# A change to a kernel

A Trainium2 kernel in Tile for eight cores. Each change is traced through the code before it is run; then its result is given, and at the end why.

## The inputs

From the reference program:

~~~python
kernel_name = 'mk_xattn_ffn_d2_seqx_r4_b1f57e'
~~~

The reference program's inputs, by name, type and shape, before any split over the cores:

~~~text
x: bfloat16 [16, 128, 256]
ctx_1024: bfloat16 [16, 128, 256]
L0_xattn_Wq: bfloat16 [256, 256]
L0_xattn_Wkv: bfloat16 [256, 512]
L0_xattn_Wout: bfloat16 [256, 256]
L0_ffn_clip_x: bfloat16 [1]
L0_ffn_clip_down: bfloat16 [1]
L0_ffn_w_gate: bfloat16 [704, 256]
L0_ffn_w_up: bfloat16 [704, 256]
L0_ffn_w_down: bfloat16 [256, 704]
L1_xattn_igate_kernel: bfloat16 [768, 4]
L1_xattn_igate_bias: bfloat16 [4]
L1_xattn_fgate_kernel: bfloat16 [768, 4]
L1_xattn_fgate_bias: bfloat16 [4]
L1_xattn_rms_scale: bfloat16 [64]
L1_ffn_gate_w: bfloat16 [256, 8]
L1_ffn_w1: bfloat16 [8, 256, 1024]
L1_ffn_w3: bfloat16 [8, 256, 1024]
L1_ffn_w2: bfloat16 [8, 1024, 256]
~~~

## The kernel

This version passes the check below. Parts that the changes do not touch are left out, as marked.

~~~python
from contextlib import ExitStack
from concourse import bass, mybir
import concourse.tile as tile
from concourse.dve_ops import TENSOR_MUL_SAT
from concourse.kernels.custom_comms.operand import DstId, remote_transfer
from concourse.libnrt import TRN2_NUM_CORES_PER_NODE, PhysicalAddress, get_dma_mask_from_physical, logical_to_physical_core_id
F32 = mybir.dt.float32
BF = mybir.dt.bfloat16
F16 = mybir.dt.float16
I32 = mybir.dt.int32
U32 = mybir.dt.uint32
ACT = mybir.ActivationFunctionType
ALU = mybir.AluOpType
AX = mybir.AxisListType
P = 128
# ... lines 16 to 29 left out
def _body(tc, nc, ins, outs, st):
    V, S, G, T, SY = nc.vector, nc.scalar, nc.gpsimd, nc.tensor, nc.sync
    big = st.enter_context(tc.sbuf_pool(name="big", bufs=1))
    kp = st.enter_context(tc.sbuf_pool(name="kp", bufs=1))
    sm = st.enter_context(tc.sbuf_pool(name="sm", bufs=1))
    front = ExitStack()
    con = front.enter_context(tc.sbuf_pool(name="con", bufs=1))
    wk = front.enter_context(tc.sbuf_pool(name="wk", bufs=2))
    x_d, c_d = ins["x"], ins["ctx_1024"]
    out = outs[0]
    slots = {}
    consts = {}
    def const(en, v):
        if (en, v) not in consts:
            r = en.alloc_register(f"c{v}")
            en.reg_mov(r, v)
            consts[en, v] = r
        return consts[en, v]
    S.preload_act_table_set("natural_log_exp_and_others")
# ... lines 49 to 51 left out
    S.dma_start(out=cx[:], in_=c_d.rearrange("b p d -> p b d"))
# ... lines 53 to 68 left out
    SY.dma_start(out=clip[:, 0:1], in_=ins["L0_ffn_clip_x"][:].unsqueeze(0).to_broadcast([P, 1]))
    SY.dma_start(out=clip[:, 1:2], in_=ins["L0_ffn_clip_down"][:].unsqueeze(0).to_broadcast([P, 1]))
# ... lines 71 to 74 left out
    for i, nm in enumerate(("L1_xattn_igate_bias", "L1_xattn_fgate_bias")):
        for b in range(2):
            SY.dma_start(out=gb[4 * b : 4 * b + 4, i : i + 1], in_=ins[nm][:].unsqueeze(1))
    rms = con.tile([P, 64], BF, name="rms")
    SY.dma_start(out=rms[:], in_=ins["L1_xattn_rms_scale"][:].unsqueeze(0).to_broadcast([P, 64]))
    gw = con.tile([P, 2, 8], BF, name="gw")
    SY.dma_start(out=gw[:], in_=ins["L1_ffn_gate_w"].rearrange("(k p) e -> p k e", p=P))
    moe_w = []
    for e in range(8):
        moe_w.append((
# ... lines 85 to 89 left out
    for e in range(8):
        moe_q.append((moe_w[e][0], ins["L1_ffn_w1"][e].rearrange("(k p) f -> p k f", p=P)))
        moe_q.append((moe_w[e][1], ins["L1_ffn_w3"][e].rearrange("(k p) f -> p k f", p=P)))
        moe_q.append((moe_w[e][2], ins["L1_ffn_w2"][e].rearrange("(c p) d -> p c d", p=P)))
    last = [None]
    def moe_load(n, after=None):
        for _ in range(min(n, len(moe_q))):
            t, src = moe_q.pop(0)
            d = SY.dma_start(out=t[:], in_=src)
            if after is not None:
                tc.add_manual_dep(d.ins, after.ins.name, mybir.DependencyInfo(mybir.DependencyClass.Sync, mybir.DependencyReason.DATA), reason="pace")
                after = None
            elif last[0] is not None:
# ... lines 103 to 105 left out
    zer = kp.tile([P, 512], BF, name="zer")
    V.memset(zer[:], 0.0)
    idb = kp.tile([P, P], BF, name="idb")
    G.memset(idb[:], 0.0)
    G.affine_select(out=idb[:], in_=idb[:], pattern=[[-1, P]], compare_op=ALU.not_equal, fill=1.0, base=0, channel_multiplier=1)
    idh = con.tile([P, P], F16, name="idh")
    G.tensor_copy(idh[:], idb[:])
# ... lines 113 to 116 left out
        G.affine_select(out=evn[r, 0:1], in_=evn[r, 0:1], pattern=[[0, 1]], compare_op=ALU.is_ge, fill=0.0, base=15, channel_multiplier=-1)
        G.affine_select(out=evn[r, 1:2], in_=evn[r, 1:2], pattern=[[0, 1]], compare_op=ALU.is_ge, fill=0.0, base=-16, channel_multiplier=1)
    oh32 = con.tile([P, 8], BF, name="oh32")
    G.memset(oh32[:], 0.0)
    for q in range(4):
        r = slice(32 * q, 32 * q + 32)
        G.affine_select(out=oh32[r], in_=oh32[r], pattern=[[1, 8]], compare_op=ALU.not_equal, fill=1.0, base=0, channel_multiplier=-1)
    vau = con.tile([P, 2, 16, 17], F16, name="vau")
    G.memset(vau[:, :, :, 16:17], 1.0)
    mneg = []
    for q in range(4):
        t = con.tile([P, 2, 32], BF, name=f"mneg{q}")
        G.memset(t[:], 0.0)
        mneg.append(t)
    ones = con.tile([P, P], BF, name="ones")
    V.memset(ones[:], 1.0)
    onef = con.tile([P, P], F32, name="onef")
    V.memset(onef[:], 1.0)
    noh = con.tile([40, 8], BF, name="noh")
    G.tensor_scalar(out=noh[:], in0=oh32[0:40], scalar1=-1.0, scalar2=None, op0=ALU.mult)
    M2 = con.tile([40, P], BF, name="M2")
    G.memset(M2[:], 0.0)
    A2 = con.tile([40, P], BF, name="A2")
    G.memset(A2[:], 0.0)
    tri = con.tile([P, P], BF, name="tri")
    G.affine_select(out=tri[:], in_=ones[:], pattern=[[1, P]], compare_op=ALU.is_gt, fill=0.0, base=0, channel_multiplier=-1)
    neg = con.tile([P, 4, P], BF, name="neg")
    G.affine_select(out=neg[:], in_=zer[:].rearrange("p (a b) -> p a b", a=4), pattern=[[0, 4], [1, P]], compare_op=ALU.is_ge, fill=-1e30, base=0, channel_multiplier=-1)
    ioti = con.tile([P, 256], I32, name="ioti")
    G.iota(ioti[:], pattern=[[1, 256]], base=0, channel_multiplier=0)
    iob = kp.tile([P, 256], BF, name="iob")
    G.tensor_copy(iob[:], ioti[:])
    io8 = con.tile([P, 8], F32, name="io8")
# ... lines 150 to 157 stand in the diff
        G.memset(t[64:128, 5:6], 1.0)
        wm.append(t)
    ln_t = {}
    def ln_bn(xin, b, tag):
        if tag not in ln_t:
            ln_t[tag] = (sm.tile([P, 2, 6], F32, name=f"st6{tag}"), sm.tile([P, 2, 2], F32, name=f"mv{tag}"), sm.tile([P, 2, 1], F32, name=f"lv{tag}"), sm.tile([P, 2, 1], F32, name=f"rs{tag}"))
        V.bn_stats(ln_t[tag][0][:, b], xin(b))
    def ln_ag(b, tag):
        V.bn_aggr(ln_t[tag][1][:, b], ln_t[tag][0][:, b])
    def ln_stats(xin, b, tag):
        ln_bn(xin, b, tag)
        ln_ag(b, tag)
    def ln_eps(bs, tag):
        st6, mv, lv, rs = ln_t[tag]
        V.tensor_scalar(out=lv[:, bs], in0=mv[:, bs, 1:2], scalar1=1e-5, scalar2=None, op0=ALU.add)
    def ln_rstd(bs, tag):
        st6, mv, lv, rs = ln_t[tag]
        S.activation(lv[:, bs], lv[:, bs], ACT.Ln)
        S.activation(rs[:, bs], lv[:, bs], ACT.Exp, scale=-0.5)
    def ln_apply(xin, dst, b, tag):
        st6, mv, lv, rs = ln_t[tag]
        V.tensor_scalar(out=dst[:, b], in0=xin(b), scalar1=mv[:, b, 0:1], scalar2=rs[:, b], op0=ALU.subtract, op1=ALU.mult)
    wT, sws, ivs, q16s = [], [], [], []
    for i in range(2):
        wT.append(con.tile([P, 2, 704], BF, name=f"wT{i}"))
        sws.append(sm.tile([P, 6], F32, name=f"sw{i}"))
        ivs.append(sm.tile([P, 6], F32, name=f"iv{i}"))
        q16s.append(con.tile([P, 6, 256], F16, name=f"q16{i}", tag=f"q16{i}"))
    dmx = sm.tile([P, 2], F32, name="dmx")
    dsc = sm.tile([P, 2], F32, name="dsc")
    div = sm.tile([P, 2], F32, name="div")
    d16 = con.tile([P, 2, 704], F16, name="d16", tag="d16")
    wdT = con.tile([P, 6, 256], BF, name="wdT")
    def w_reduce(i, part):
        lo, hi, n_p = ((0, 2, P), (2, 4, P), (4, 5, P), (5, 6, 64))[part]
        V.tensor_reduce(out=wm[i][:n_p, lo:hi], in_=wnat[i][:n_p, lo:hi], axis=AX.X, op=ALU.max, apply_absolute_value=True)
    def w_scale(i):
        V.tensor_scalar(out=sws[i][:], in0=wm[i][:], scalar1=1.0 / 127.0, scalar2=None, op0=ALU.mult)
        V.reciprocal(ivs[i][:], sws[i][:])
        for c in range(6):
            n_p = P if c < 5 else 64
            G.tensor_scalar(out=q16s[i][:n_p, c], in0=wnat[i][:n_p, c], scalar1=ivs[i][:n_p, c : c + 1], scalar2=R16, op0=ALU.mult, op1=ALU.add)
    def w_int(i):
        V.tensor_scalar(out=wnat[i][:, 0:5], in0=q16s[i][:, 0:5], scalar1=R16, scalar2=127.0, op0=ALU.subtract, op1=ALU.min)
        V.tensor_scalar(out=wnat[i][0:64, 5], in0=q16s[i][0:64, 5], scalar1=R16, scalar2=127.0, op0=ALU.subtract, op1=ALU.min)
    def d_reduce(k):
        V.tensor_reduce(out=dmx[:, k : k + 1], in_=wdn[:, k], axis=AX.X, op=ALU.max, apply_absolute_value=True)
    def d_scale():
        V.tensor_scalar(out=dsc[:], in0=dmx[:], scalar1=1.0 / 127.0, scalar2=None, op0=ALU.mult)
        V.reciprocal(div[:], dsc[:])
        for k in range(2):
            G.tensor_scalar(out=d16[:, k], in0=wdn[:, k], scalar1=div[:, k : k + 1], scalar2=R16, op0=ALU.mult, op1=ALU.add)
    def d_int():
        for k in range(2):
            V.tensor_scalar(out=wdn[:, k], in0=d16[:, k], scalar1=R16, scalar2=dsc[:, k : k + 1], op0=ALU.subtract, op1=ALU.mult)
    EN = mybir.EngineType
    cur = [None]
    def small(shape, dt, name):
        return cur[0].tile(shape, dt, name=name, tag="sml", bufs=2)
    def one(shape, dt, name):
        return cur[0].tile(shape, dt, name=name, tag="one", bufs=5)
# ... lines 219 to 224 left out
    def transposed(src, idt, dt, name, engines, by="k", alloc=one, out_dt=None):
        dst = [con.tile([P, 2, P], out_dt or dt, name=f"{name}{h}") for h in range(2)]
        for h in range(2):
            pt = alloc([P, 2, P], dt, f"p{name}{h}")
            for g in range(2):
                k, b = (h, g) if by == "k" else (g, h)
                T.transpose(pt[:, g], src[:, b, k * P : k * P + P], idt[:])
            engines[h](dst[h][:], pt[:])
# ... lines 233 to 235 left out
    def w_transpose(i, k):
        pt = one([P, 704], BF, "ptw")
        for c in range(6):
            n_p = P if c < 5 else 64
            T.transpose(pt[:, c * P : c * P + n_p], wnat[i][:n_p, c, k * P : k * P + P], idb[:n_p, :n_p])
        S.activation(wT[i][:, k], pt[:], ACT.Identity)
    def d_transpose(g):
        pt = one([P, 3, 256], BF, "ptd")
        for c3 in range(3):
            c = 3 * g + c3
            n_p = P if c < 5 else 64
            for k in range(2):
                T.transpose(pt[:n_p, c3, k * P : k * P + P], wdn[:, k, c * P : c * P + n_p], idb[:])
        if g == 0:
            S.activation(wdT[:, 0:3], pt[:], ACT.Identity)
        else:
            S.activation(wdT[:, 3:5], pt[:, 0:2], ACT.Identity)
            S.activation(wdT[0:64, 5], pt[0:64, 2], ACT.Identity)
    dum[0] = st.enter_context(tc.psum_pool(name="psD", bufs=1)).tile([P, 512], F32, name="dum")
    psA = ExitStack()
    cur[0] = psA.enter_context(tc.psum_pool(name="psA", bufs=1))
    ordered = ExitStack()
    ordered.enter_context(tc.manual_schedule(engines={EN.PE, EN.DVE, EN.Activation}))
    if True:
        for en, vals in ((T, (1, 2, 128)), (V, (1, 2, 128, 256)), (S, (1, 2, 128, 256))):
            for v in vals:
                const(en, v)
        warm(5)
        xb = lambda b: x[:, b]
        xn = con.tile([P, 2, 256], F16, name="xn")
# ... lines 266 to 268 left out
        cxT = transposed(cx, idb, BF, "cxT", (act_copy, V.tensor_copy))
        ln_rstd(slice(0, 2), "a")
        warm(2)
        kT = [con.tile([P, 2, 256], F16, name=f"kT{par}") for par in range(2)]
# ... lines 273 to 275 left out
        for t in range(2):
# ... lines 277 to 280 left out
            if t == 0:
                for par in range(2):
                    S.activation(kT[par][:, t], pk[:], ACT.Copy, scale=evn[:, par : par + 1])
        xnT = transposed(xn, idh, F16, "xnT", (V.tensor_copy, act_copy))
        for par in range(2):
            V.tensor_scalar(out=kT[par][:, 1], in0=pks[1][:], scalar1=evn[:, par : par + 1], scalar2=None, op0=ALU.mult)
        qT = [con.tile([P, 256], F16, name=f"qT{t}") for t in range(2)]
# ... lines 288 to 292 left out
        def v_proj(b):
            pv = small([P, 256], F32, "pv")
# ... lines 295 to 300 left out
        def s_unit(b, g):
# ... lines 302 to 307 left out
            V.tensor_reduce(out=mneg[2 * b + g // 2][:, g % 2, 0:4], in_=ps_s[:], axis=AX.X, op=ALU.max, negate=True)
        def m_unit(b, u, cp):
            pm = small([P, P], BF, "pm")
            r2 = slice(64 * u, 64 * u + 64)
            T.transpose(pm[r2, :], mneg[2 * b + u][:].rearrange("p a c -> p (a c)"), idb[:])
            mT = wk.tile([P, P], BF, name="mT")
            cp(mT[r2, :], pm[r2, :])
            return mT
        class Unit:
            def __init__(self, b, g):
                self.b, self.r = slice(b * P, b * P + P), slice(32 * g, 32 * g + 32)
                self.ps = one([P, 4, P], F32, "ps_t")
                self.at = wk.tile([P, 4, P], F16, name="at", bufs=4)
            def score(self, c):
                t, par = c // 2, c % 2
                T.matmul(self.ps[:, c], lhsT=kT[par][self.r, t, self.b], rhs=qT[t][self.r, self.b], start=(c == 0), stop=False, skip_group_check=True)
            def shift(self, c, mT):
                T.matmul(self.ps[:, c], lhsT=oh32[self.r, c : c + 1].to_broadcast([32, P]), rhs=mT[self.r, :], start=False, stop=(c == 3), skip_group_check=True)
            def exp(self):
                S.activation(self.at[:], self.ps[:], ACT.Exp, scale=0.25)
# ... lines 328 to 335 left out
        def av_unit(b, g, at):
            if g == 0:
                po_t[b] = small([P, 16, 17], F32, "po")
# ... lines 339 to 341 left out
        def o_norm(b):
            po = po_t[b]
            rc = sm.tile([P, 16, 1], F32, name=f"rc{b}")
            V.reciprocal(rc[:], po[:, :, 16:17])
            ob = wk.tile([P, 16, 16], F16, name="ob")
            V.tensor_tensor(out=ob[:], in0=po[:, :, 0:16], in1=rc[:].to_broadcast([P, 16, 16]), op=ALU.mult)
            return ob
        def o_T(b, ob, cp):
            pt = small([P, 2, P], F16, "pto")
            oT = con.tile([P, 2, P], F16, name=f"oT{b}")
            for k in range(2):
                T.transpose(pt[:, k], ob[:].rearrange("p h d -> p (h d)")[:, k * P : k * P + P], idh[:])
            cp(oT[:], pt[:])
            return oT
        def o_proj(b, oT):
            pw = small([P, 256], F32, "pw")
            for k in range(2):
                T.matmul(pw[:], lhsT=oT[:, k], rhs=wo[:, k], start=(k == 0), stop=(k == 1))
            V.tensor_tensor(out=x1[b][:], in0=x[:, b], in1=pw[:], op=ALU.add)
# ... lines 361 to 363 left out
        def extremes(b):
            V.tensor_reduce(out=ext[:, b, 0:1], in_=x1[b][:], axis=AX.X, op=ALU.max)
            V.tensor_reduce(out=ext[:, b, 1:2], in_=x1[b][:], axis=AX.X, op=ALU.min)
# ... lines 367 to 437 left out
        V.tensor_scalar(out=ext[:, 1], in0=ext[:, 1], scalar1=mvb[:, 1, 0:1], scalar2=rsb[:, 1], op0=ALU.subtract, op1=ALU.mult)
        V.tensor_reduce(out=ext[:, 0, 0:1], in_=h0[:, 0], axis=AX.X, op=ALU.max, apply_absolute_value=True)
        hm1 = sm.tile([P, 1], F32, name="hm01")
        V.tensor_reduce(out=hm1[:], in_=ext[:].rearrange("p a b -> p (a b)")[:, 0:4], axis=AX.X, op=ALU.max, apply_absolute_value=True)
# ... lines 442 to 457 left out
        pr0 = small([1, P], F32, "pr")
        T.transpose(pr0[:], hm1[:], idf[:])
        lm0 = sm.tile([1, 1], F32, name="lm0")
        V.tensor_reduce(out=lm0[:], in_=pr0[:], axis=AX.X, op=ALU.max)
        gcx = sm.tile([40, P], F32, name="gcx")
        S.activation(gcx[:], pgx[:], ACT.Identity, bias=gbf[:])
        tc.keep_in_program_order(S.preload_act_table_set("silu_and_others"))
        V.tensor_scalar(out=sg[:], in0=sg[:], scalar1=1.0, scalar2=None, op0=ALU.add)
        V.reciprocal(sg[:], sg[:])
        for which in range(2):
            G.tensor_scalar(out=sgr[:, which], in0=onef[0:1, :], scalar1=sg[0:1, which : which + 1], scalar2=1.0 / 127.0, op0=ALU.mult, op1=ALU.mult)
# ... lines 469 to 477 left out
        def exchange(lm, which):
# ... lines 479 to 483 left out
            pg = small([P, 8], F32, "pg")
            T.matmul(pg[:], lhsT=sgr[:, which], rhs=gm[:], start=True, stop=True)
            s = sm.tile([P, 1], F32, name=f"s{which}")
            r = V.tensor_reduce(out=s[:], in_=pg[:], axis=AX.X, op=ALU.max)
# ... lines 488 to 492 left out
        xq = wk.tile([P, 2, 256], F16, name="xq16")
        sgu = sm.tile([P, 2, 6], F32, name="sgu")
        warm(3)
        V.tensor_scalar(out=xq[:], in0=h0[:], scalar1=ix[:], scalar2=R16, op0=ALU.mult, op1=ALU.add)
        V.tensor_scalar(out=xq[:], in0=xq[:], scalar1=R16 - 128.0, scalar2=R16 + 127.0, op0=ALU.max, op1=ALU.min)
        xqT = transposed(
            xq, idh, F16, "xqT",
            (lambda o, i: V.tensor_scalar(out=o, in0=i, scalar1=R16, scalar2=None, op0=ALU.subtract), lambda o, i: S.activation(o, i, ACT.Copy, bias=-R16)),
            out_dt=BF,
        )
        for i in range(2):
            V.tensor_scalar(out=sgu[:, i], in0=sws[i][:], scalar1=sx[:], scalar2=None, op0=ALU.mult)
# ... lines 505 to 507 left out
        for c in range(6):
            n_p = P if c < 5 else 64
            pgu = one([P, 2, 256], F32, "pgu")
            ga = wk.tile([P, 256], F32, name="ga")
            for i in range(2):
                for k in range(2):
                    T.matmul(pgu[:n_p, i], lhsT=wT[i][:, k, c * P : c * P + n_p], rhs=flat(xqT[k]), start=(k == 0), stop=(k == 1))
            S.activation(ga[:n_p], pgu[:n_p, 0], ACT.Silu, scale=sgu[:n_p, 0, c : c + 1])
            V.tensor_tensor(out=hh[:n_p, c], in0=ga[:n_p], in1=pgu[:n_p, 1], op=ALU.mult)
            if c != 1:
                q = max(c - 1, 0)
                V.tensor_reduce(out=hmc[:, q : q + 1], in_=hh[:, q], axis=AX.X, op=ALU.max, apply_absolute_value=True)
        V.tensor_reduce(out=hmc[:64, 5:6], in_=hh[:64, 5], axis=AX.X, op=ALU.max, apply_absolute_value=True)
        hm2 = sm.tile([P, 1], F32, name="hm2")
        V.tensor_tensor_reduce(out=hmc[:], in0=hmc[:], in1=sgu[:, 1], scale=1.0, scalar=0.0, op0=ALU.mult, op1=ALU.max, accum_out=hm2[:])
        warm(3)
        pr1 = small([1, P], F32, "pr")
        T.transpose(pr1[:], hm2[:], idf[:])
        lm1 = sm.tile([1, 1], F32, name="lm1")
        V.tensor_reduce(out=lm1[:], in_=pr1[:], axis=AX.X, op=ALU.max)
        d_int()
        warm(1)
        d_transpose(0)
        d_transpose(1)
        warm(4)
        rm1 = con.tile([P, 64], F32, name="rm1")
        G.tensor_scalar(out=rm1[:], in0=rms[:], scalar1=1.0, scalar2=None, op0=ALU.add)
        cau = con.tile([P, 2, 4, P], F16, name="cau")
        cxh = cx[:].rearrange("p b (h d) -> p b h d", d=64)
        G.tensor_copy(cau[:, :, :, 0:64], cxh)
        for b in range(2):
# ... lines 539 to 546 stand in the diff
        for k in range(2):
            T.matmul(pgs[:], lhsT=oneh[:].to_broadcast([P, P]), rhs=gw[:, k], start=(k == 0), stop=(k == 1))
        ngs = sm.tile([P, 8], F32, name="ngs")
        S.activation(ngs[:], pgs[:], ACT.Copy, scale=-1.0)
        sh, ih = exchange(lm1, 1)
        hA = con.tile([P, 3, 256], F16, name="hA", tag="q160")
        hB = con.tile([P, 3, 256], F16, name="hB", tag="d16")
        hq = con.tile([P, 6, 256], BF, name="hq", tag="q161")
        shu = sm.tile([P, 6], F32, name="shu")
        x2 = [con.tile([P, 256], F32, name=f"x2{b}") for b in range(2)]
        x2b = lambda b: x2[b][:]
        V.tensor_scalar(out=shu[:], in0=sgu[:, 1], scalar1=ih[:], scalar2=None, op0=ALU.mult)
        warm(6)
        for c in range(3):
            S.activation(hA[:, c], hh[:, c], ACT.Copy, scale=shu[:, c : c + 1], bias=R16)
        tc.keep_in_program_order(S.preload_act_table_set("natural_log_exp_and_others"))
        for c in range(3, 6):
            n_p = P if c < 5 else 64
            V.tensor_scalar(out=hB[:n_p, c - 3], in0=hh[:n_p, c], scalar1=shu[:n_p, c : c + 1], scalar2=R16, op0=ALU.mult, op1=ALU.add)
        cuts = ((hB[:, 0:2], hq[:, 3:5]), (hB[0:64, 2], hq[0:64, 5]))
        for t, o in cuts:
            V.tensor_scalar(out=t, in0=t, scalar1=R16 - 128.0, scalar2=R16 + 127.0, op0=ALU.max, op1=ALU.min)
        for t, o in cuts:
            V.tensor_scalar(out=o, in0=t, scalar1=R16, scalar2=None, op0=ALU.subtract)
        V.tensor_scalar(out=hA[:], in0=hA[:], scalar1=R16 - 128.0, scalar2=R16 + 127.0, op0=ALU.max, op1=ALU.min)
        V.tensor_scalar(out=hq[:, 0:3], in0=hA[:], scalar1=R16, scalar2=None, op0=ALU.subtract)
        pd = [one([P, 256], F32, "pd") for b in range(2)]
        for b, half in ((0, (3, 4, 5)), (1, (3, 4, 5)), (0, (0, 1, 2)), (1, (0, 1, 2))):
            for c in half:
                n_p = P if c < 5 else 64
                T.matmul(pd[b][:], lhsT=hq[:n_p, c, b * P : b * P + P], rhs=wdT[:n_p, c], start=(c == 3), stop=(c == 2))
# ... lines 578 to 584 left out
        qn = con.tile([P, 2, 256], F16, name="qn")
        for b in range(2):
            V.scalar_tensor_tensor(out=x2[b][:], in0=pd[b][:], scalar=sh[:], in1=x1[b][:], op0=ALU.mult, op1=ALU.add)
# ... lines 588 to 590 left out
        pgt = small([40, P], F32, "pgt")
        T.matmul(pgt[:], lhsT=idf[0:40, 0:40], rhs=gcx[:], start=True, stop=False)
        pD = [one([P, 4, P], F32, f"pD{b}") for b in range(2)]
        for b in range(2):
            T.matmul(pD[b][:], lhsT=idb[:], rhs=neg[:], start=True, stop=False, skip_group_check=True)
        qnT = [con.tile([P, 2, P], F16, name=f"qnT{b}") for b in range(2)]
        warm(4)
        for b in range(2):
            pt = small([P, 2, P], F16, "pqn") if b == 0 else one([P, 2, P], F16, "pqn")
            for k in range(2):
                T.transpose(pt[:, k], qn[:, b, k * P : k * P + P], idh[:])
            (V.tensor_copy if b == 0 else act_copy)(qnT[b][:], pt[:])
# ... lines 603 to 617 left out
        V.tensor_scalar(out=lf[:], in0=pgt[0:8], scalar1=0.0, scalar2=None, op0=ALU.min)
# ... lines 619 to 621 left out
        V.tensor_tensor(out=lf[:], in0=lf[:], in1=ab[:], op=ALU.subtract)
        Cc = sm.tile([8, P], F32, name="Cc")
        V.tensor_tensor_scan(out=Cc[:], data0=one8[:], data1=lf[:], initial=0.0, op0=ALU.mult, op1=ALU.add)
        aa = sm.tile([8, P], F32, name="aa")
        V.tensor_tensor(out=aa[:], in0=ig[:], in1=Cc[:], op=ALU.subtract)
        MM = sm.tile([8, P], F32, name="MM")
        V.tensor_tensor_scan(out=MM[:], data0=aa[:], data1=aa[:], initial=-3e38, op0=ALU.max, op1=ALU.max)
        G.tensor_copy(A2[0:8, :], aa[:])
        G.tensor_tensor(out=A2[32:40, :], in0=aa[:], in1=A2[0:8, :], op=ALU.subtract)
        warm(9)
        V.tensor_copy(M2[0:8, :], MM[:])
        V.tensor_tensor(out=M2[32:40, :], in0=MM[:], in1=M2[0:8, :], op=ALU.subtract)
        mt = sm.tile([8, P], F32, name="mt")
        V.tensor_tensor(out=mt[:], in0=Cc[:], in1=MM[:], op=ALU.add)
# ... lines 636 to 638 left out
        V.scalar_tensor_tensor(out=nmc[:], in0=mvc[:, :, 0:1], scalar=-1.0, in1=rsc[:], op0=ALU.mult, op1=ALU.mult)
# ... lines 640 to 642 left out
        for t, by in ((ngr, rsc), (ngm, nmc)):
            for b in range(2):
                G.tensor_scalar(out=t[:, b], in0=ngs[:], scalar1=by[:, b], scalar2=None, op0=ALU.mult)
        dT = [con.tile([P, 4, P], F32, name=f"dT{b}") for b in range(2)]
        for b in range(2):
            T.matmul(pD[b][:], lhsT=A2[:], rhs=oh32[0:40, 4 * b : 4 * b + 4].unsqueeze(2).to_broadcast([40, 4, P]), start=False, stop=False, skip_group_check=True)
            for h in range(4):
                bh = 4 * b + h
                T.matmul(pD[b][:, h], lhsT=noh[:, bh : bh + 1].to_broadcast([40, P]), rhs=M2[:], start=False, stop=(h == 3), skip_group_check=True)
            S.activation(dT[b][:], pD[b][:], ACT.Exp)
        pT = small([P, 8], F32, "pT")
# ... lines 654 to 657 left out
        cT = [[con.tile([P, 2, P], F16, name=f"cT{b}{par}") for par in range(2)] for b in range(2)]
        pc = [one([P, 4, P], F32, f"pc{b}") for b in range(2)]
        pnn = [small([P, 4], F32, "pnn") for b in range(2)]
        x3 = [kp.tile([P, 256], F32, name=f"x3{b}") for b in range(2)]
        x3b = lambda b: x3[b][:]
        sq = [wk.tile([P, 4, 64], F32, name=f"sq{b}", bufs=1) for b in range(2)]
        tt = [wk.tile([P, 4, 64], F32, name=f"tt{b}", bufs=1) for b in range(2)]
# ... lines 665 to 668 left out
        for b in range(2):
            for par in range(2):
                V.scalar_tensor_tensor(out=cT[b][par][:], in0=pS[par][:, b], scalar=0.125, in1=dT[b][:].rearrange("p (k r) t -> p k r t", r=2)[:, :, par], op0=ALU.mult, op1=ALU.mult)
# ... lines 672 to 677 left out
        V.tensor_scalar(out=em[:], in0=em[:], scalar1=1e-6, scalar2=None, op0=ALU.add)
        for b in range(2):
            V.scalar_tensor_tensor(out=nn[:, b], in0=pnn[b][:], scalar=1e-6, in1=em[:, b], op0=ALU.add, op1=ALU.max)
            V.tensor_reduce(out=ms[b][:], in_=sq[b][:], axis=AX.X, op=ALU.add)
            V.scalar_tensor_tensor(out=n2[:, b], in0=nn[:, b], scalar=64e-6, in1=nn[:, b], op0=ALU.mult, op1=ALU.mult)
            V.tensor_tensor(out=ms[b][:], in0=ms[b][:], in1=n2[:, b], op=ALU.add)
            S.activation(ms[b][:], ms[b][:], ACT.Ln, scale=1.0 / 64.0)
            S.activation(cf[b][:], ms[b][:], ACT.Exp, scale=-0.5)
        def x3_mul(b):
            V.tensor_tensor(out=tt[b][:], in0=pc[b][:, :, 64:128], in1=cf[b][:].unsqueeze(2).to_broadcast([P, 4, 64]), op=ALU.mult)
        warm(10)
        xs = con.tile([P, 2, 256], F16, name="xs")
        yT = [con.tile([P, 2, P], F16, name=f"yT{b}") for b in range(2)]
        pl = [None, None]
        for b in range(2):
            x3_mul(b)
            V.tensor_tensor(out=x3[b][:], in0=tt[b][:].rearrange("p h d -> p (h d)"), in1=x2[b][:], op=ALU.add)
            S.activation(xs[:, b], x3[b][:], ACT.Identity, scale=rsc[:, b], bias=nmc[:, b])
        ln_bn(x3b, 0, "d")
        for b in range(2):
            pt = one([P, 2, P], F16, f"pyT{b}")
            for k in range(2):
                T.transpose(pt[:, k], xs[:, b, k * P : k * P + P], idh[:])
            (V.tensor_copy if b == 0 else act_copy)(yT[b][:], pt[:])
# ... lines 702 to 710 left out
        ix8 = sm.tile([P, 2, 8], U32, name="ix8")
        V.tensor_tensor(out=zb[:, 0], in0=ngm[:, 0], in1=pl[0][:], op=ALU.add)
        ln_ag(1, "d")
        V.scalar_tensor_tensor(out=z[:, 0], in0=ngr[:, 0], scalar=mvd[:, 0, 0:1], in1=zb[:, 0], op0=ALU.mult, op1=ALU.add)
        ln_eps(slice(0, 2), "d")
        ln_rstd(slice(0, 2), "d")
        V.max(out=mx8[:, 0], in_=z[:, 0])
        V.max_index(out=ix8[:, 0], in_max=mx8[:, 0], in_values=z[:, 0])
        V.tensor_tensor(out=zb[:, 1], in0=ngm[:, 1], in1=pl[1][:], op=ALU.add)
        V.scalar_tensor_tensor(out=z[:, 1], in0=ngr[:, 1], scalar=mvd[:, 1, 0:1], in1=zb[:, 1], op0=ALU.mult, op1=ALU.add)
        V.max(out=mx8[:, 1], in_=z[:, 1])
        V.max_index(out=ix8[:, 1], in_max=mx8[:, 1], in_values=z[:, 1])
        nmr = sm.tile([P, 2, 1], F32, name="nmr")
        rr = sm.tile([P, 2, 1], F32, name="rr")
        G.tensor_scalar(out=nmr[:], in0=mvd[:, :, 0:1], scalar1=-1.0, scalar2=None, op0=ALU.mult)
        G.tensor_tensor(out=nmr[:], in0=nmr[:], in1=rsd[:], op=ALU.mult)
        G.tensor_tensor(out=rr[:], in0=rsd[:], in1=isc[:], op=ALU.mult)
        y = kp.tile([P, 2, 256], F16, name="y")
        for b in range(2):
            S.activation(y[:, b], x3[b][:], ACT.Identity, scale=rsd[:, b], bias=nmr[:, b])
        ixf = sm.tile([P, 2, 2], F32, name="ixf")
        V.tensor_copy(ixf[:], ix8[:, :, 0:2])
        oh = sm.tile([P, 2, 2, 8], F32, name="oh")
        V.tensor_tensor(out=oh[:], in0=io8[:].unsqueeze(1).unsqueeze(1).to_broadcast([P, 2, 2, 8]), in1=ixf[:].unsqueeze(3).to_broadcast([P, 2, 2, 8]), op=ALU.is_equal)
        mk = sm.tile([P, 2, 8], BF, name="mk")
        V.tensor_tensor(out=mk[:], in0=oh[:, :, 0], in1=oh[:, :, 1], op=ALU.add)
        dl = sm.tile([P, 2, 1], F32, name="dl")
        V.tensor_tensor(out=dl[:], in0=mx8[:, :, 1:2], in1=mx8[:, :, 0:1], op=ALU.subtract)
        V.tensor_tensor(out=dl[:], in0=dl[:], in1=rr[:], op=ALU.mult)
        S.activation(dl[:], dl[:], ACT.Exp)
# ... lines 741 to 754 stand in the diff
        T.matmul(pp[:, 1], lhsT=ones[:], rhs=mk[:, 0], start=False, stop=True)
        T.matmul(dum[0][:, 256:512], lhsT=idf[:], rhs=x3[1][:], start=False, stop=False, skip_group_check=True)
# ... lines 757 to 785 stand in the diff
    ps = st.enter_context(tc.psum_pool(name="ps2", bufs=1))
    if True:
        acc = dum[0][:].rearrange("p (b d) -> p b d", b=2)
        lastsel = [None]
        def select(e, en=G):
            Se = kp.tile([P, 2, 256], BF, name="Se", bufs=4)
            for b in range(2):
# ... lines 793 to 799 stand in the diff
            return pg
        def gathered(e, pg):
            yg = kp.tile([P, 2, 256], BF, name="yg", bufs=2)
            V.tensor_copy(yg[:].shape_from_register(rv["n"][e]), pg[:].shape_from_register(rv["n"][e]))
            return yg
        def turn(e, Se):
            pt = ps.tile([P, 512], F32, name="pst", bufs=1)
            pb = pt[:, 0:256].bitcast(BF).rearrange("p (s b t) -> p s b t", s=2, b=2)
            for sb in range(2):
                for b in range(2):
                    T.matmul(pt[:, 256 + sb : 257 + sb], lhsT=Se[:, b, sb * P : sb * P + P], rhs=wh[:, b, e : e + 1], start=(b == 0), stop=(b == 1))
# ... lines 811 to 823 stand in the diff
            pa = [ps.tile([P, 2, 256], F32, name=f"pa{i}", bufs=2) for i in range(2)]
            for i in range(2):
                for ch in range(2):
                    c = 2 * cp + ch
                    for k in range(2):
                        T.matmul(pa[i][:, ch].shape_from_register(rt["n"][e]), lhsT=moe_w[e][i][:, k, c * P : c * P + P], rhs=yg[:, k].shape_from_register(rt["n"][e]), start=(k == 0), stop=(k == 1))
            sl = wk.tile([P, 2, 256], BF, name="sl")
            S.activation(sl[:].shape_from_register(ra["n"][e]), pa[0][:].shape_from_register(ra["n"][e]), ACT.Silu)
            V.custom_op(
                TENSOR_MUL_SAT,
                out=hT[:, 2 * cp : 2 * cp + 2, 0:255].shape_from_register(rv["n"][e]),
                in0=pa[1][:, :, 0:255].shape_from_register(rv["n"][e]),
                in1=sl[:, :, 0:255].shape_from_register(rv["n"][e]),
                s0=3.38e38,
# ... lines 838 to 889 stand in the diff
            if 0 < e < 5:
                Ses[e + 3] = select(e + 3)
            if e == 4:
                for t in (every, hT7):
                    d = G.memset(t[:], 0.0)
                    tc.add_manual_dep(d.ins, lastsel[0].ins.name, mybir.DependencyInfo(mybir.DependencyClass.NoSync, mybir.DependencyReason.DATA), reason="order")
            if 0 < e < 7:
# ... lines 897 to 923 stand in the diff
    with tc.collective(replica_groups=RG, shared_outs=[every[:]], sems=7) as cc:
        for arm in tc.SwitchCoreId([mybir.EngineType.Pool, mybir.EngineType.SP, mybir.EngineType.Activation], n=ARMS):
            me, to, masks = route(arm)
            if me == 0:
                cc.wait_entry_barrier(synchronizes=[every[:]])
                for r in range(7, 0, -1):
                    cc.wait_inc(cc.sems[r - 1], masks[r].bit_count(), acquire=[every[:, r - 1]])
                for r in (0, 7, 6, 5, 4, 3, 2, 1):
                    en = (S, SY)[r % 2]
                    en.dma_start(out=out[2 * r : 2 * r + 2].rearrange("b p d -> p b d"), in_=every[:, r - 1].rearrange("p (b d) -> p b d", b=2) if r else yo[:])
            else:
                pa = PhysicalAddress.from_phys(to)
                cc.remote_dma_fused([
                    remote_transfer(
                        dst_ids=[DstId(rid=pa.rid, pnc=pa.pnc)],
                        dma_engine_mask=masks[me],
                        remote_sem=cc.sems[me - 1].sem,
                        src=yo[:].rearrange("p b d -> p (b d)"),
                        dst=every[:, me - 1],
                    )
                ])
~~~

## The check

Each version is built for the chip and then run in the instruction-level simulator with its race detector on. The run must end, and the outputs must be finite and agree with the reference within bounds. A version can fail by a data race, a semaphore race, a deadlock, NaN or inf, wrong values, a read of memory that it has not written, or a refusal by the build. The simulator fills memory that was never written with NaN and refuses most reads of bytes that still belong to an earlier tile. Tile gives a tile its slot at its first write; tiles of one tag take their slots in the order in which the code first writes them, while other ready work may be reordered; a deadlock over slots is found when the kernel is built.

## Change 1, to the kernel above

~~~diff
--- before.py
+++ after.py
@@ -150,8 +150,12 @@
     G.tensor_copy(io8[:], ioti[:, 0:8])
     idf = kp.tile([P, P], F32, name="idf")
     G.tensor_copy(idf[:], idb[:])
-    ots = [kp.tile([P, 2, 256], BF, name=f"ot{q}") for q in range(2)]
-    ST1 = [kp.tile([P, 2, P], BF, name=f"ST1{e}") for e in range(8)]
+    iog = kp.tile([P, 512], F16, name="iog")
+    for h in range(2):
+        G.tensor_scalar(out=iog[:, 256 * h : 256 * h + 256], in0=ioti[:], scalar1=256 * h, scalar2=None, op0=ALU.add)
+    otG = kp.tile([P, 2, 768], BF, name="otG")
+    ST1 = kp.tile([P, 2, P], BF, name="ST1")
+    op8 = sm.tile([P, 8], F32, name="op8")
     wm = []
     for i in range(2):
         t = sm.tile([P, 6], F32, name=f"wmx{i}")
@@ -539,8 +543,8 @@
             G.tensor_tensor(out=cau[:, b, :, 64:128], in0=cxh[:, b], in1=rm1[:].unsqueeze(1).to_broadcast([P, 4, 64]), op=ALU.mult)
         one8 = sm.tile([8, P], F32, name="one8")
         G.memset(one8[:], 1.0)
-        for t in ots + ST1:
-            G.memset(t[:], 0.0)
+        for t, v in ((otG, 0.0), (ST1, 0.0), (op8, 1.0)):
+            G.memset(t[:], v)
         oneh = sm.tile([P, 1], F16, name="oneh")
         G.memset(oneh[:], 1.0)
         pgs = small([P, 8], F32, "pgs")
@@ -741,14 +745,16 @@
         S.activation(dl[:], dl[:], ACT.Identity, bias=1.0)
         ohd = sm.tile([P, 2, 8], F32, name="ohd")
         G.tensor_tensor(out=ohd[:], in0=oh[:, :, 0], in1=oh[:, :, 1], op=ALU.subtract)
-        tc.keep_in_program_order(S.preload_act_table_set("silu_and_others"))
         warm(4)
         T.matmul(dum[0][:, 0:256], lhsT=idf[:], rhs=x3[0][:], start=True, stop=False, skip_group_check=True)
         wa = sm.tile([P, 2, 1], F32, name="wa")
         wh = sm.tile([P, 2, 8], F16, name="wh")
-        pn = small([1, 8], F32, "pn")
-        for b in range(2):
-            T.matmul(pn[:], lhsT=ones[:, 0:1], rhs=mk[:, b], start=(b == 0), stop=(b == 1))
+        pn = small([P, 8], F32, "pn")
+        for b in range(2):
+            T.matmul(pn[:], lhsT=ones[:], rhs=mk[:, b], start=(b == 0), stop=(b == 1))
+        cnt = sm.tile([P, 8], F32, name="cnt")
+        S.activation(cnt[:], pn[:], ACT.Copy)
+        tc.keep_in_program_order(S.preload_act_table_set("silu_and_others"))
         pp = small([P, 2, 8], F32, "pp")
         T.matmul(pp[:, 0], lhsT=tri[:], rhs=mk[:, 0], start=True, stop=True)
         T.matmul(pp[:, 1], lhsT=tri[:], rhs=mk[:, 1], start=True, stop=False)
@@ -757,29 +763,33 @@
         ni = sm.tile([1, 8], I32, name="ni")
         mi = sm.tile([1, 8], I32, name="mi")
         n1 = sm.tile([1, 8], F32, name="n1")
-        V.tensor_scalar(out=ni[:], in0=pn[:], scalar1=1.0, scalar2=None, op0=ALU.max)
-        V.tensor_scalar(out=n1[:], in0=pn[:], scalar1=128.0, scalar2=127.0, op0=ALU.is_gt, op1=ALU.mult)
+        V.tensor_scalar(out=ni[:], in0=pn[0:1], scalar1=1.0, scalar2=None, op0=ALU.max)
+        G.tensor_scalar(out=n1[:], in0=cnt[0:1], scalar1=128.0, scalar2=127.0, op0=ALU.is_gt, op1=ALU.mult)
         pos = sm.tile([P, 2, 8], F32, name="pos")
         V.scalar_tensor_tensor(out=pos[:], in0=pp[:], scalar=1.0, in1=mk[:], op0=ALU.add, op1=ALU.mult)
         V.tensor_scalar(out=pos[:], in0=pos[:], scalar1=-1.0, scalar2=None, op0=ALU.add)
-        V.tensor_scalar(out=mi[:], in0=n1[:], scalar1=1.0, scalar2=None, op0=ALU.add)
+        G.tensor_scalar(out=mi[:], in0=n1[:], scalar1=1.0, scalar2=None, op0=ALU.add)
         psA.close()
     front.close()
     wk = st.enter_context(tc.sbuf_pool(name="wk2", bufs=2))
-    def shapes(en, src, name, dims):
-        rv = [en.alloc_register(f"{name}{q}") for q in range(8)]
+    def shapes(en, src, name, dims, n=8):
         one_, cs = const(en, 1), [(const(en, a), const(en, b)) for a, b in dims]
-        en.load(rv, src[:])
+        if (en, name) not in loaded:
+            loaded[en, name] = [en.alloc_register(f"{name}{q}") for q in range(n)]
+            en.load(loaded[en, name], src)
+        rv = loaded[en, name]
         res = []
         for a, b in cs:
             slot = slots.get(en, 0)
-            slots[en] = slot + 8
-            regs = [en.shape_register(slot + q) for q in range(8)]
-            for g in range(0, 8, 4):
-                en.move_shape(regs[g : g + 4], [[(one_, rv[q]), (a, b), (one_, one_), (one_, one_)] for q in range(g, g + 4)])
+            slots[en] = slot + n
+            regs = [en.shape_register(slot + q) for q in range(n)]
+            for g in range(0, n, 4):
+                q1 = min(g + 4, n)
+                en.move_shape(regs[g:q1], [[(one_, rv[q]), (a, b), (one_, one_), (one_, one_)] for q in range(g, q1)])
             res.append(regs)
         return res
     rt, ra, rv = {}, {}, {}
+    loaded = {}
     hTs = [wk.tile([P, 8, 256], BF, name=f"hT{q}", bufs=1) for q in range(2)]
     hT7 = wk.tile([P, 8, 256], BF, name="hT7", bufs=1)
     every = wk.tile([P, 7, 512], BF, name="every", bufs=1)
@@ -793,7 +803,7 @@
                 lastsel[0] = en.tensor_scalar(out=Se[:, b], in0=iob[:], scalar1=pos[:, b, e : e + 1], scalar2=None, op0=ALU.is_equal)
             return Se
         def gather(e, Se):
-            pg = ps.tile([P, 2, 256], F32, name="pg", tag="g", bufs=1)
+            pg = bank
             for k in range(2):
                 for b in range(2):
                     T.matmul(pg[:, k].shape_from_register(rt["n"][e]), lhsT=y[:, b, k * P : k * P + P], rhs=Se[:, b].shape_from_register(rt["n"][e]), start=(b == 0), stop=(b == 1))
@@ -811,13 +821,13 @@
             for b in range(2):
                 T.transpose(pb[:, 0, b], Se[:, b, 0:P], idb[:])
             for b in range(2):
-                T.matmul(pb[:, 1, b].shape_from_register(rt["m"][e]), lhsT=Se[:, b, P : 2 * P], rhs=idb[:].shape_from_register(rt["m"][e]), is_transpose=True, start=True, stop=True)
+                T.matmul(pb[:, 1, b].shape_from_register(rt["m"][0]), lhsT=Se[:, b, P : 2 * P], rhs=idb[:].shape_from_register(rt["m"][0]), is_transpose=True, start=True, stop=True)
             return pt, pb
         def turned(e, pt, pb):
-            ST = wk.tile([P, 2, P], BF, name="ST", bufs=5)
-            ws = wk.tile([P, 2], F32, name="ws", bufs=5)
+            ST = wk.tile([P, 2, P], BF, name="ST", bufs=1)
+            ws = wk.tile([P, 2], F32, name="ws", bufs=1)
             S.activation(ST[:], pb[:, 0], ACT.Copy)
-            S.activation(ST1[e][:].shape_from_register(ra["m"][e]), pb[:, 1].shape_from_register(ra["m"][e]), ACT.Copy)
+            S.activation(ST1[:].shape_from_register(ra["m"][0]), pb[:, 1].shape_from_register(ra["m"][0]), ACT.Copy)
             S.activation(ws[:], pt[:, 256:258], ACT.Copy)
             return ST, ws
         def up(e, cp, yg, hT):
@@ -838,52 +848,94 @@
                 s1=-3.38e38,
             )
         def down(e, hT):
-            po = ps.tile([P, 2, 256], F32, name="po2", tag="g", bufs=1)
+            po = bank
             for d in range(2):
                 for c in range(8):
                     T.matmul(po[:, d].shape_from_register(rt["n"][e]), lhsT=moe_w[e][2][:, c, d * P : d * P + P], rhs=hT[:, c].shape_from_register(rt["n"][e]), start=(c == 0), stop=(c == 7))
             return po
         def lower(e, po):
-            S.activation(ots[e % 2][:].shape_from_register(ra["n"][e]), po[:].shape_from_register(ra["n"][e]), ACT.Copy)
-        def back(e):
-            ot = ots[e % 2]
-            pt = ps.tile([P, 512], F32, name="pot", bufs=1)
-            pb = pt[:, 0:256].bitcast(BF).rearrange("p (s d t) -> p s d t", s=2, d=2)
-            for d in range(2):
-                T.transpose(pb[:, 0, d], ot[:, d, 0:P], idb[:])
-            for d in range(2):
-                T.matmul(pb[:, 1, d].shape_from_register(rt["m"][e]), lhsT=ot[:, d, P : 2 * P], rhs=idb[:].shape_from_register(rt["m"][e]), is_transpose=True, start=True, stop=True)
-            return pb
+            S.activation(otG[:, :, bass.ds(offr[e], 256)] if e else otG[:, :, 0:256], po[:], ACT.Copy)
+        STg = [wk.tile([P, 2, 2, P], BF, name=f"STg{q}", bufs=1) for q in range(2)]
+        oeg = [wk.tile([P, 2, 2, P], BF, name=f"oeg{q}", bufs=1) for q in range(2)]
+        sel = [wk.tile([P, 2, 512], BF, name=f"sel{k}", bufs=1) for k in range(2)]
+        def turn_packed(q):
+            pt = ps.tile([P, 512], F32, name="pst", bufs=1)
+            pb = pt[:, 0:256].bitcast(BF).rearrange("p (j b t) -> p j b t", j=2, b=2)
+            for j in range(2):
+                for b in range(2):
+                    T.transpose(pb[:, j, b], sel[0][:, b, 256 * q + P * j : 256 * q + P * j + P], idb[:])
+            S.activation(STg[q][:], pb, ACT.Copy)
+        def back_packed(q):
+            pt = ps.tile([P, 512], F32, name=("pot", "pst")[q], bufs=1)
+            pb = pt[:, 0:256].bitcast(BF).rearrange("p (j d t) -> p j d t", j=2, d=2)
+            for j in range(2):
+                for d in range(2):
+                    T.transpose(pb[:, j, d], otG[:, d, 256 * q + P * j : 256 * q + P * j + P], idb[:])
+            if q == 0:
+                S.activation(oeg[q][:], pb, ACT.Copy)
+            else:
+                V.tensor_copy(oeg[q][:], pb)
+        def scatter_packed():
+            for q in range(2):
+                for j in range(2):
+                    for b in range(2):
+                        T.matmul(acc[:, b], lhsT=STg[q][:, j, b], rhs=oeg[q][:, j].rearrange("p d t -> p (d t)"), start=False, stop=False, skip_group_check=True)
         def gated(e, ws, pb):
-            oe = wk.tile([P, 2, 2, P], BF, name="oe", bufs=3)
+            oe = wk.tile([P, 2, 2, P], BF, name="oe", bufs=1)
             V.tensor_scalar(out=oe[:, 0], in0=pb[:, 0], scalar1=ws[:, 0:1], scalar2=None, op0=ALU.mult)
-            V.tensor_scalar(out=oe[:, 1].shape_from_register(rv["m"][e]), in0=pb[:, 1].shape_from_register(rv["m"][e]), scalar1=ws[:, 1:2], scalar2=None, op0=ALU.mult)
+            V.tensor_scalar(out=oe[:, 1].shape_from_register(rv["m"][0]), in0=pb[:, 1].shape_from_register(rv["m"][0]), scalar1=ws[:, 1:2], scalar2=None, op0=ALU.mult)
             return oe
         def scatter(e, ST, oe):
             for b in range(2):
                 T.matmul(acc[:, b], lhsT=ST[:, b], rhs=oe[:, 0].rearrange("p d t -> p (d t)"), start=False, stop=(e == 7), skip_group_check=True)
-                T.matmul(acc[:, b].rearrange("p (d t) -> p d t", d=2).shape_from_register(rt["mm"][e]), lhsT=ST1[e][:, b], rhs=oe[:, 1].shape_from_register(rt["mm"][e]), start=False, stop=(e == 7), skip_group_check=True)
+                T.matmul(acc[:, b].rearrange("p (d t) -> p d t", d=2).shape_from_register(rt["mm"][0]), lhsT=ST1[:, b], rhs=oe[:, 1].shape_from_register(rt["mm"][0]), start=False, stop=(e == 7), skip_group_check=True)
         def down_last(e, hT, between):
             po = ps.tile([P, 2, 2, P], F32, name="po3", tag="pa0", bufs=2)
             for c in range(8):
                 if c in between:
                     between[c]()
                 T.matmul(po[:, 0], lhsT=hT[:, c, 0:P], rhs=moe_w[e][2][:, c].rearrange("p (d t) -> p d t", d=2), start=(c == 0), stop=False, skip_group_check=True)
-                T.matmul(po[:, 1].shape_from_register(rt["mm"][e]), lhsT=hT[:, c, P : 2 * P], rhs=moe_w[e][2][:, c].rearrange("p (d t) -> p d t", d=2).shape_from_register(rt["mm"][e]), start=False, stop=(c == 7), skip_group_check=True)
+                T.matmul(po[:, 1].shape_from_register(rt["mm"][0]), lhsT=hT[:, c, P : 2 * P], rhs=moe_w[e][2][:, c].rearrange("p (d t) -> p d t", d=2).shape_from_register(rt["mm"][0]), start=False, stop=(c == 7), skip_group_check=True)
             return po
         Ses = {2: select(2), 3: select(3)}
-        (rt["n"],) = shapes(T, ni, "n", ((1, 1),))
+        (rt["n"],) = shapes(T, ni[:], "n", ((1, 1),))
         Se = select(0, V)
         V.reciprocal(wa[:], dl[:])
         Ses[1] = select(1, V)
-        (rv["n"],) = shapes(V, ni, "n", ((256, 2),))
-        (ra["n"],) = shapes(S, ni, "n", ((256, 2),))
+        (rv["n"],) = shapes(V, ni[:], "n", ((256, 2),))
+        (ra["n"],) = shapes(S, ni[:], "n", ((256, 2),))
+        bank = ps.tile([P, 2, 256], F32, name="bank", bufs=1)
+        T.matmul(bank[:].rearrange("p k n -> p (k n)"), lhsT=ST1[:, 0], rhs=otG[:, 0, 0:512], start=True, stop=True)
         yg = gathered(0, gather(0, Se))
         for b in range(2):
             V.scalar_tensor_tensor(out=wh[:, b], in0=ohd[:, b], scalar=wa[:, b], in1=oh[:, b, 1], op0=ALU.mult, op1=ALU.add)
-        rt["m"], rt["mm"] = shapes(T, mi, "m", ((1, 1), (128, 2)))
-        STs, oes = {}, {}
+        off = sm.tile([P, 8], F32, name="off")
+        offi = sm.tile([1, 8], I32, name="offi")
+        V.tensor_tensor_scan(out=off[:], data0=op8[:], data1=cnt[:], initial=0.0, op0=ALU.mult, op1=ALU.add)
+        V.tensor_tensor(out=off[:], in0=off[:], in1=cnt[:], op=ALU.subtract)
+        V.tensor_copy(offi[:], off[0:1])
         Ses[0] = Se
+        g = sm.tile([P, 2, 2], F32, name="g")
+        wb = sm.tile([P, 2, 1], F32, name="wb")
+        posg = sm.tile([P, 2, 8], F32, name="posg")
+        ohp = sm.tile([P, 2, 2, 8], F32, name="ohp")
+        offr = []
+        def place():
+            V.memset(off[:, 7:8], -4096.0)
+            V.tensor_scalar(out=wb[:], in0=wa[:], scalar1=-1.0, scalar2=1.0, op0=ALU.mult, op1=ALU.add)
+            V.tensor_tensor(out=posg[:], in0=pos[:], in1=off[:].unsqueeze(1).to_broadcast([P, 2, 8]), op=ALU.add)
+            V.tensor_tensor(out=ohp[:], in0=oh[:], in1=posg[:].unsqueeze(2).to_broadcast([P, 2, 2, 8]), op=ALU.mult)
+            V.tensor_reduce(out=g[:], in_=ohp[:], axis=AX.X, op=ALU.add)
+        def select_packed(k, b):
+            V.tensor_scalar(out=sel[k][:, b], in0=iog[:], scalar1=g[:, b, k : k + 1], scalar2=(wa, wb)[k][:, b], op0=ALU.is_equal, op1=ALU.mult)
+        def select_both(b):
+            V.tensor_tensor(out=sel[0][:, b], in0=sel[0][:, b], in1=sel[1][:, b], op=ALU.add)
+        packed = {
+            1: [place],
+            2: [lambda: select_packed(0, 0), lambda: select_packed(1, 0)],
+            3: [lambda: select_both(0), lambda: select_packed(0, 1)],
+            4: [lambda: select_packed(1, 1), lambda: select_both(1)],
+        }
         for e in range(8):
             hT = hTs[e % 2] if e < 7 else hT7
             up(e, 0, yg, hT)
@@ -897,27 +949,35 @@
                 yg_n = gathered(e + 1, gather(e + 1, Ses[e + 1]))
             up(e, 1, yg, hT)
             if e == 0:
-                (ra["m"],) = shapes(S, mi, "m", ((128, 2),))
-            if e == 0:
                 yg_n = gathered(1, gather(1, Ses[1]))
-                (rv["m"],) = shapes(V, mi, "m", ((128, 2),))
-            if e > 1:
-                oes[e - 2] = gated(e - 2, STs[e - 2][1], back(e - 2))
-            tn = turn(e, Ses.pop(e))
+                offr = [None] + [S.value_load(offi[:, q : q + 1], min_val=0, max_val=512) for q in range(1, 7)]
+            todo = packed.get(e, ())
+            if todo:
+                todo[0]()
+            if e == 5:
+                turn_packed(0)
+                for en, d in ((T, rt), (S, ra), (V, rv)):
+                    r = shapes(en, mi[:, 7:8], "m", ((1, 1), (128, 2)) if en is T else ((128, 2),), n=1)
+                    d["m"] = r[0]
+                    d["mm"] = r[-1]
+            if e == 6:
+                turn_packed(1)
+            if e == 7:
+                tn = turn(7, Ses[7])
             up(e, 2, yg, hT)
-            STs[e] = turned(e, *tn)
+            if e == 7:
+                ST, ws = turned(7, *tn)
             if e > 0:
                 lower(e - 1, down(e - 1, hTs[(e - 1) % 2]))
+            if len(todo) > 1:
+                todo[1]()
             up(e, 3, yg, hT)
-            if 1 < e < 7:
-                scatter(e - 2, STs.pop(e - 2)[0], oes.pop(e - 2))
             yg = yg_n
-        def finish_6():
-            oes[6] = gated(6, STs[6][1], back(6))
-        po = down_last(7, hT7, {2: finish_6})
-        scatter(5, STs[5][0], oes[5])
-        scatter(6, STs[6][0], oes[6])
-        scatter(7, STs[7][0], gated(7, STs[7][1], po))
+        back_packed(0)
+        back_packed(1)
+        po = down_last(7, hT7, {})
+        scatter_packed()
+        scatter(7, ST, gated(7, ws, po))
         yo = kp.tile([P, 2, 256], BF, name="yo")
         S.activation(yo[:], acc, ACT.Copy)
     ordered.close()
~~~

### Trace

1. Hunks in order.
   - Constants: `ots` and the eight `ST1` go; `iog` (F16, 512), `otG` (BF, 2x768), one `ST1` and `op8` come.
   - Memsets on GpSimd cover `otG`, `ST1` and `op8`.
   - Routing: `pn` grows to [P, 8]; `cnt` is a new ACT copy; the silu table preload moves after it; `n1` and `mi` move to GpSimd.
   - `shapes` gains `n` and a `loaded` cache.
   - `gather` and `down` share one PSUM tile `bank`.
   - `lower` writes a 256-column window of `otG` at a register offset.
   - New helpers are `turn_packed`, `back_packed`, `scatter_packed`, `place`, `select_packed` and `select_both`.
   - In the loop, experts 0 to 6 take the packed path and expert 7 keeps the old one.

2. PSUM budget. Old `ps2`: tag "g" 1, `pst` 1, `pot` 1, `pa0` 2, `pa1` 2, which is 7 banks, plus `dum`, 8 in all. New: `bank` 1 replaces "g" 1 and the rest stays, with `back_packed` reusing `pot` and `pst`. The total is still 8 of 8.

3. SBUF. The three replaced `kp` entries were 2048 + 4096 = 6144 bytes; the new ones are 1024 + 3072 + 512 = 4608. In `wk2`, `ST` falls by 2048 and `oe` by 2048, while `STg` adds 2048, `oeg` 2048 and `sel` 4096. Net growth is about 2.6 KiB plus small `sm` tiles. The total cannot be formed from the printed lines.

4. Does `cnt` have valid rows everywhere? `T.matmul(pn[:], lhsT=ones[:], rhs=mk[:, b], ...)` uses a 128-column stationary operand, so all 128 rows hold the column sums. `S.activation(cnt[:], pn[:], ACT.Copy)` and V's `ni` both read that bank. The Trainium skill says that two reads by different engines in one bank and quadrant collide too. Tile orders same-bank accesses by two engines within a tensor, so the two reads are serialised. GpSimd then reads `cnt`, which is SBUF and legal for it. `n1` becomes 0 or 127 and `mi` 1 or 128, as before.

5. Offsets. `tensor_tensor_scan` with `op8` = 1 computes state*1 + cnt, an inclusive sum; subtracting `cnt` makes it exclusive. With counts 60, 70, 64, ... it gives 0, 60, 130, .... `op8` is set by `(op8, 1.0)`. `offi` is copied from row 0 before `place` does `V.memset(off[:, 7:8], -4096.0)`, and V runs in program order with tile dependencies. Only columns 1 to 6 of `offi` are loaded, so the memset cannot disturb them.

6. Is the window in bounds? Each of 256 tokens has two experts, so an exclusive sum is at most 512. `bass.ds(offr[e], 256)` ends at most at 768, the width of `otG`, and `max_val=512` agrees. For e = 0 the static branch `otG[:, :, 0:256]` avoids `offr[0]`, which is None. `offr` is filled at e = 0 and `lower(0)` first runs at e = 1.

7. `lower` reads all of `po[:]` though `down` writes only n columns. Are the others unwritten? The matmul `T.matmul(bank[:].rearrange("p k n -> p (k n)"), lhsT=ST1[:, 0], rhs=otG[:, 0, 0:512], start=True, stop=True)` writes 512 fp32 columns on 128 partitions, the whole tile, from zeroed operands. Later `start=True` matmuls clear bits, not data, as the Trainium skill says of PSUM, so stale columns hold finite earlier results. The n-shaped groups run one after another, d = 0 finished before d = 1 starts, so no clear cuts an open sum.

8. Does the stale tail corrupt `otG`? Take counts 60 and 70: `lower(0)` writes 0:256, with 60:256 junk; `lower(1)` writes 60:316, covering the junk from 60 on; `lower(2)` writes 130:386. Each later window starts where the valid part ends and ACT executes them in order, with the overlap seen by Tile as same-tile writes. After `lower(6)`, junk remains from the start of expert 7's range on. A zero count gives n = 1 and the same offset next, so its one column is overwritten or left unselected. The remaining question is whether anything selects junk.

9. Selection. `pos` is the rank for a routed token; `posg` adds `off`; `ohp` keeps the chosen expert's entry and `g[:, b, k]` is its sum. For experts 0 to 6 it is a unique value in 0 to 511. For expert 7 it is rank - 4096, which matches no `iog` entry. F16 holds 0 to 511 exactly and F32 `g` is exact. Columns 256h + 0..255 of `iog` come from `ioti` plus 256h. Thus junk columns meet weight 0 and finite data gives 0.

10. Weights. The old `wh` is (oh0 - oh1)*wa + oh1, so rank one gets wa and rank two 1 - wa. `wb` is -wa + 1 and `(wa, wb)[k]` matches. Both scalar operands are F32 [P, 1], satisfying the common dtype rule. `sel` is BF, a rounding of about 2^-9 on the gates, small beside the bf16 expert outputs.

11. Timing of `packed`. e = 1 runs `place`; e = 2 both selections for b = 0; e = 3 `select_both(0)` and then (0, 1); e = 4 (1, 1) and then `select_both(1)`. `turn_packed(0)` comes at e = 5, `turn_packed(1)` at e = 6. All four quarters of `sel[0]` are written first. `wa` is written by `V.reciprocal` before the loop.

12. Layouts. `turn_packed` transposes `sel[0][:, b, 128-column chunk]` into [packed, token]; `back_packed` transposes `otG[:, d, chunk]` into [packed, feature]. `scatter_packed` has K = 128 packed rows, M = 128 tokens and N = 256 features, summed over q and j to 512 rows. Both transposes write BF, matching the sources, in aligned even runs.

13. Slots and deadlock. `pst` is written at e = 5, 6, 7 and in `back_packed(1)`; each has its reader issued before the next writer on in-order engines. At e = 7, ACT runs `turned`, `lower(6)`, then the last Silu, then the `pot` copy; PE's `back_packed(0)` waits on `lower(6)`, which waits on `down(6)`, issued earlier. No cycle. `bank` alternates gather, `gathered`, down, `lower`. `Se` tiles of experts 0 to 6 now end at gather, so the four slots free earlier.

14. Expert 7. `rt["m"][0]`, `ra["m"][0]`, `rv["m"][0]` and `rt["mm"][0]` come from `mi[:, 7:8]` at e = 5, used at e = 7. For T two dims give r[0] = m and r[-1] = mm; for the others both name one list. With `n=1`, `range(0, 1, 4)` runs once with q1 = 1. With m = 1 only column 0 of `ST1` is rewritten, with zeros; the memset covers the rest, and `oe[:, 1]` is read only in the columns written.

15. Registers on ACT: eight for n, one for m, six offsets, four constants, 19 against 20 before; address arithmetic may add a few. The Trainium skill does not say a limit.

16. Weighing. No fault was found. The riskiest new access is `lower`'s full read of `bank` with a register-offset write; the initial zero matmul closes the read, and the 768 width closes the write. Residual risk is in the builder's treatment of one-register shape moves and in SBUF space. The forecast is a pass.

Verdict before the run: it passes the check (chance of passing: 77 in 100).

### Result

The version passed the check.

## Why change 1 passed

A near version read memory that it had not written, or went out of bounds:

~~~text
concourse.bass_interp.WorkerFailure: Worker process crashed during simulation: 1 (exit code 1), 2 (exit code 1), 3 (exit code 1), 4 (exit code 1), 5 (exit code 1), 6 (exit code 1), 7 (exit code 1), 8 (exit code 1)
Worker 1 raised RuntimeError: Attempt to read data for psum tensor po2_1402 (id: 96) accessed memory that's potentially conflicting with
- pz_1215 (line 907, id: 78)
- pg_1364 (line 806, id: 91)
~~~

From that version to this one:

~~~diff
--- before.py
+++ after.py
@@ -804,5 +804,5 @@
             return Se
         def gather(e, Se):
-            pg = ps.tile([P, 2, 256], F32, name="pg", tag="g", bufs=1)
+            pg = bank
             for k in range(2):
                 for b in range(2):
@@ -849,5 +849,5 @@
             )
         def down(e, hT):
-            po = ps.tile([P, 2, 256], F32, name="po2", tag="g", bufs=1)
+            po = bank
             for d in range(2):
                 for c in range(8):
@@ -905,6 +905,6 @@
         (rv["n"],) = shapes(V, ni[:], "n", ((256, 2),))
         (ra["n"],) = shapes(S, ni[:], "n", ((256, 2),))
-        pz = ps.tile([P, 512], F32, name="pz", tag="g", bufs=1)
-        T.matmul(pz[:], lhsT=ST1[:, 0], rhs=otG[:, 0, 0:512], start=True, stop=True)
+        bank = ps.tile([P, 2, 256], F32, name="bank", bufs=1)
+        T.matmul(bank[:].rearrange("p k n -> p (k n)"), lhsT=ST1[:, 0], rhs=otG[:, 0, 0:512], start=True, stop=True)
         yg = gathered(0, gather(0, Se))
         for b in range(2):
~~~

The easiest place to break is `lower`. It reads all of `po[:]`, while `down` writes only the columns that `rt["n"][e]` gives. Two things make that read safe.

- `T.matmul(bank[:].rearrange("p k n -> p (k n)"), lhsT=ST1[:, 0], rhs=otG[:, 0, 0:512], start=True, stop=True)` first writes all 512 columns, with zeros because both operands were memset.
- `pg = bank` and `po = bank` keep gather and down on that same tile, so the unwritten tail is older data of the tile's own.

The near version had the same zero matmul, but into `pz`, and it made a fresh `pg` and `po2` in slot "g". The message says that the read of `po2_1402` touched memory potentially conflicting with `pz_1215` and `pg_1364`: the tail still belonged to the slot's earlier tiles. The rule, stated in the check and shown by the message, is that most reads of bytes that still belong to an earlier tile are refused, even if they hold finite values.

The stale tail itself does no harm in `otG`. Each later window starts where the valid part ends and overwrites it, and what remains past expert 6 meets a zero in `sel`. On a chip the near version would likely have read finite leftovers there; not run.

The trace in hindsight. The forecast was right. Step 7 decided it: it asked about the unwritten columns and closed on the full-width zero matmul into `bank`. It did not say that one shared tile is also needed, which the near run shows: there the same matmul wrote `pz` and did not cover `po2`.

Step 3 is slightly off: "Net growth is about 2.6 KiB". `kp` falls by 1536 bytes and `wk2` rises by 4096, which gives 2560 bytes, or 2.5 KiB, and 2432 with the smaller `ws`. Its "three replaced `kp` entries" are two, `ots` and `ST1`, as its own sum of two terms shows.

Step 13 is loose where it says that `bank` alternates: the gathers of experts 0, 1 and 2 all come before the first `down`, and `down(5)` and `down(6)` have no gather between them. Each result is still read before the next write, so its conclusion stands.

The pass settles the doubts left in steps 3, 15 and 16 for this build: SBUF space, the ACT register count and one-register shape moves all went through.

To carry over. When a full-width read replaces a read sized by a register, check that every byte was written under that same tile; filling an earlier tile of the same tag does not count in this checker.
